# A change to a kernel

A Trainium2 kernel in raw Bass. Each change is traced through the code before it is run; then its result is given, and at the end why.

## The inputs

From the reference program:

~~~python
kernel_name = 'mk_recurrent_d2_jaxref_r8_51aa2b'
~~~

The reference program's inputs, by name, type and shape:

~~~text
L0_attn_inputs: float32 [16, 512, 128]
L0_attn_Wq: float32 [1024, 128]
L0_attn_Wk: float32 [256, 128]
L0_attn_Wv: float32 [256, 128]
L0_attn_Wo: float32 [128, 1024]
L0_attn_q_norm_w: float32 [64]
L0_attn_k_norm_w: float32 [64]
L0_ffn_router_weight: float32 [16, 128]
L0_ffn_e_bias: float32 [16]
L0_ffn_gate_w: float32 [16, 64, 128]
L0_ffn_up_w: float32 [16, 64, 128]
L0_ffn_down_w: float32 [16, 128, 64]
L0_ffn_sh_gate_w: float32 [128, 128]
L0_ffn_sh_up_w: float32 [128, 128]
L0_ffn_sh_down_w: float32 [128, 128]
L1_attn_ln1_g: float32 [128]
L1_attn_ln1_b: float32 [128]
L1_attn_wq: float32 [128, 128]
L1_attn_bq: float32 [128]
L1_attn_wk: float32 [128, 128]
L1_attn_bk: float32 [128]
L1_attn_wv: float32 [128, 128]
L1_attn_bv: float32 [128]
L1_attn_wproj: float32 [128, 128]
L1_attn_bproj: float32 [128]
L1_attn_ln2_g: float32 [128]
L1_attn_ln2_b: float32 [128]
L1_attn_w1: float32 [128, 512]
L1_attn_b1: float32 [512]
L1_attn_w2: float32 [512, 128]
L1_attn_b2: float32 [128]
L1_ffn_w_gate: float32 [352, 128]
L1_ffn_w_up: float32 [352, 128]
L1_ffn_w_down: float32 [128, 352]
~~~

## The kernel

This version passes the check below. Parts that the changes do not touch are left out, as marked.

~~~python
import numpy as np
import concourse.bass as bass
from concourse import mybir
from contextlib import ExitStack
F = mybir.dt.float32
R = mybir.dt.float32r
I32 = mybir.dt.int32
ACT = mybir.ActivationFunctionType
ALU = mybir.AluOpType
AX = mybir.AxisListType
B, S, HID = 16, 512, 128
P = 128
NT = S // P
H, KV, DH = 16, 4, 64
REP = H // KV
GH = REP + 1
GW = (REP + 2) * DH
E, K, G, TG, IM = 16, 4, 4, 2, 64
EG = E // G
NCH = E * IM // P
SCALE = 2.5
NH, HD = 16, 8
WIN = 64
QUAD = 4
PAD = WIN // 4
SP_ = S + 2 * PAD
NBLK = S // WIN
NW = 8
QTRS = NW * QUAD
FF = 4 * HID
IF = 352
NQ = IF * NT
BLOCK = 16
FCH = [(0, 128), (128, 128), (256, 96)]
UNITS = H * NT
GU = REP * NT
BIG = 3.0e38
MASKED = -30000.0
BR, BO, BL1 = (0, 1, 2, 3), 4, (5, 6, 7)
class Chain:
    def __init__(self, eng, sem):
        self.eng, self.sem, self.n = eng, sem, 0
    def put(self, ins):
        ins.then_inc(self.sem, 1)
        self.n += 1
    def wait(self):
        self.eng.wait_ge(self.sem, self.n)
    def link(self, ins):
        self.put(ins)
        self.wait()
def evac_on_act(u):
    return u % GU not in (0, 2, 5, 8, 11, 14)
def act_evacs(u):
    return sum(evac_on_act(v) for v in range(u + 1))
def dve_evacs(u):
    return u + 1 - act_evacs(u)
LAG_T, LAG_O = 2, 3
WARM_START, WARM_END = 0, 14
TAIL = UNITS
NORM = TAIL + 2
MOE = {TAIL + 2 + c: c for c in range(NCH + 1)}
NEXT = TAIL + 2 + NCH + 1
PROJ = {GU * (g - 1) + at: NT * g + t for g in range(1, KV) for t, at in enumerate((3, 6, 9, 11))}
PROJ_NEXT = {NEXT + t: NT * KV + t for t in range(NT)}
CTXT = {GU * (g + 1) + 8 + 2 * j: 2 * g + j for g in range(KV - 1) for j in range(2)}
CTXT |= {TAIL + 3: 2 * (KV - 1), TAIL + 4: 2 * KV - 1}
DOWN = {NEXT: (0, 1), NEXT + 1: (2, 3)}
OUTP = {NEXT + 2: (0, 1), NEXT + 3: (2, 3)}
LOGIT = NEXT + 3
ROUTE = (15, 16, 17, 18, 31)
SLOTS_A = NEXT + NT + 3
class Plan:
    def __init__(self, main, ahead):
        self.main, self.ahead = main, ahead
        self.proj = {**(PROJ if main else {}), **(PROJ_NEXT if ahead else {})}
        self.split = {n + 2: p for n, p in self.proj.items()}
        self.turn = {n + (4 if p < NT * KV else 3): p for n, p in self.proj.items()}
        self.before = NT if main else NT * KV
# ... lines 79 to 102 left out
    def bank(self, kind, i):
        return BR[self.uses.index((kind, i)) % len(BR)]
    def tiles(self, p):
        return p + 1 - self.before
    def wait_tile(self, eng, sem, p):
        if self.tiles(p) > 0:
            eng.wait_ge(sem, self.tiles(p))
WINDOWS = 12
FH_PARTS = 2
MID, OVER = "mid", "over"
def wide(ap, n):
    shape = list(ap.shape)
    return ap.unsqueeze(len(shape)).broadcast_to(shape + [n])
def over(ap, n):
    return ap.unsqueeze(1).broadcast_to([ap.shape[0], n, ap.shape[1]])
def build(nc, x, wqkv, wo_t, q_w, k_w, rope_cos, rope_sin, router_t, e_bias, wg_t, wu_t, wd_t,
# ... lines 119 to 121 left out
    def sb(name, shape, dt=F):
        return ctx.enter_context(nc.sbuf_tensor(name, shape, dt))
    with ctx:
        PS = ctx.enter_context(nc.psum_tensor("PS", [P, 8, 512], F))
        WQKV = sb("WQKV", [P, KV, GW]); WO = sb("WO", [P, 8, HID])
        COS = sb("COS", [P, NT, GH, DH]); SIN = sb("SIN", [P, NT, GH, DH])
        ROUT = sb("ROUT", [P, E]); EB = sb("EB", [P, E])
        WG = sb("WG", [P, NCH + 1, P]); WU = sb("WU", [P, NCH + 1, P]); WD = sb("WD", [P, NCH + 1, HID])
        SEL = sb("SEL", [2 * E, NCH, P], R)
        ID = sb("ID", [P, P]); IDR = sb("IDR", [P, P], R)
        WQP = sb("WQP", [P, QUAD, P]); BQP = sb("BQP", [P, QUAD]); WKP = sb("WKP", [P, QUAD, P])
        BKP = sb("BKP", [P, QUAD])
        WVP = sb("WVP", [P, P]); BVP = sb("BVP", [P, P]); WPR = sb("WPR", [P, HID]); BPR = sb("BPR", [P, HID])
        LG1 = sb("LG1", [P, 1]); LB1 = sb("LB1", [P, 1]); LG2 = sb("LG2", [P, 1]); LB2 = sb("LB2", [P, 1])
        W1 = sb("W1", [P, FF]); B1 = sb("B1", [P, 4]); W2 = sb("W2", [P, 4, HID]); B2 = sb("B2", [P, HID])
        BLEND = sb("BLEND", [P, NW, P])
        WFG = sb("WFG", [P, 2 * IF]); WFD = sb("WFD", [P, 3, HID])
        HALF = sb("HALF", [P, 8])
        X = sb("X", [P, NT, HID]); XN = sb("XN", [P, NT, HID]); XNT = sb("XNT", [P, S])
        ST = sb("ST", [P, 2, NT, 6]); MV = sb("MV", [P, 2, NT, 2]); RSTD = sb("RSTD", [P, 2, NT])
        SQ = sb("SQ", [P, 2, GH, DH]); SS = sb("SS", [P, 2, GH]); RS = sb("RS", [P, 2, GH])
        QS = sb("QS", [P, 2, (2 * GH + 1) * DH], R)
        QT = sb("QT", [P, 2, REP, S], R); KT = sb("KT", [P, 2, 2, S], R)
        VE = sb("VE", [P, 2, NT, DH + 1])
        NMX = sb("NMX", [P, UNITS]); REC = sb("REC", [P, H, NT])
        ATT = sb("ATT", [P, 4 * S + 2 * NT * REP * DH + 4 * GH * DH])
# ... lines 148 to 150 left out
        PR = ATT[:, rope:rope + 2 * S].rearrange("p (i s) -> p i s", s=S)
        PT = ATT[:, rope + 2 * S:rope + 4 * S].rearrange("p (i s) -> p i s", s=S)
        CTX = ATT[:, rope + 4 * S:].rearrange("p (i t n) -> p i t n", i=2, t=NT)
        CXT = sb("CXT", [P, 8, S])
        EZ = sb("EZ", [P, NT, E]); SC = sb("SC", [P, NT, E]); SB = sb("SB", [P, NT, E]); CW = EZ
        GA = sb("GA", [P, NT * G, 4]); GM = sb("GM", [P, NT * G, 3])
        GS = sb("GS", [P, NT, 8]); GR = sb("GR", [P, NT, 8]); TOP = sb("TOP", [P, NT, 8])
        MK = sb("MK", [P, NT, E]); MR = GA[:, :, :].rearrange("p (t g) k -> p t (g k)", t=NT)
        DEN = sb("DEN", [P, NT]); C2 = sb("C2", [P, NT, 2 * E], R); CTS = sb("CTS", [2 * E, S], R)
        SG = sb("SG", [P, 2, S]); HH = sb("HH", [P, 2, S])
        GSIL = sb("GSIL", [P, NT, HID]); X1 = sb("X1", [P, NT, HID])
        X1B = sb("X1B", [P, NT, HID]); XN1 = sb("XN1", [P, NT, HID]); XL = sb("XL", [P, NT, HID])
        XLP = sb("XLP", [P, SP_]); QP = sb("QP", [P, QUAD, SP_]); KP = sb("KP", [P, QUAD, SP_])
        VB = [sb(f"VB{i}", [P, NBLK, 8, 18]) for i in range(2)]
        MX1 = sb("MX1", [P, 2, QUAD]); RC1 = sb("RC1", [P, 16])
        WATT = sb("WATT", [P, NW * P + 4 * WIN * QUAD])
        CE = WATT[:, 0:NW * P].rearrange("p (w n) -> p w n", w=NW)
        PX = WATT[:, NW * P:NW * P + 2 * QUAD * WIN].rearrange("p (i a k) -> p i a k", i=2, a=QUAD)
        PTS = WATT[:, NW * P + 2 * QUAD * WIN:].rearrange("p (i j q) -> p i j q", i=2, j=2)
        CT1 = sb("CT1", [P, S]); R2 = sb("R2", [P, NT, HID]); RES = sb("RES", [P, NT, HID])
        HT0 = sb("HT0", [P, S]); FH = sb("FH", [P, NT, IF])
        XQT, S1, OUT = HT0, RES, X1B
        GT = QP[:, :, PAD:PAD + S]
        HC = [ATT[:, rope + c * S:rope + (c + 1) * S] for c in range(NCH)] + [QP[:, 3, PAD:PAD + S]]
        TG1 = [WATT[:, NQ:NQ + S], XLP[:, PAD:PAD + S]]
        QA = WATT[:, 0:NQ].rearrange("p (t n) -> p t n", t=NT)
        QB = KP[:, :, PAD:PAD + IF]
        AM, QSC, QIV = (XL[:, i, 0:NQ // BLOCK].rearrange("p (t b) -> p t b", t=NT) for i in range(3))
        FHT = GT[:, 0:3, :]
        WRAW = ATT[:, 0:6 * P + IF]
        SELF = CXT[0:2 * E, 0:2, :].rearrange("p a (c n) -> p (a c) n", n=P)
        QW = CXT[:, 2, 0:2 * DH].rearrange("p (c d) -> p c d", c=2)
        KW = CXT[:, 3, 0:2 * DH].rearrange("p (c d) -> p c d", c=2)
        names = """loaded w_ready w_psum w_dve w_pool stored
            x_loaded x_again dchain pchain
            ln_var ln_rstd ln_done xt_psum xt_ready logit_psum logit_exp
            proj_psum v_ready sumsq rope_parts rstd_qk qn_ready hi_ready lo_ready
            queries_psum queries_copied keys_psum keys_copied
            s_psum neg_max exp_done pt_psum pt_by_act pt_by_dve pv_psum ctx_ready ctxt_psum ctxt_ready attn_psum
            comb_ready comb_psum comb_t gate_psum up_psum expand_psum silu_done up_used h_ready moe_psum
            moe_silu x1_ready
            x1_taken ln_var1 ln_rstd1 ln_done1 xn1_ready res_ready xl_psum xlp_ready
            q1_psum k1_psum q1_ready k1_ready v1_psum v1_ready
# ... lines 194 to 196 left out
            fd_psum fd_tanh out_ready out_free""".split()
        sems = {n: ctx.enter_context(nc.semaphore(n)) for n in names}
        s = type("Sems", (), sems)
        def quantise(dv, ch, x, parts=1):
            k, n = x.shape[1], x.shape[2]
            nb = n // BLOCK
            am, qsc, qiv = (q[:, 0:k, 0:nb] for q in (AM, QSC, QIV))
            v, m = QB[:, 0:k, 0:n], QA[:, 0:k, 0:n]
            blk = lambda ap: ap.rearrange("p t (b k) -> p t b k", k=BLOCK)
            cuts = [slice(k * i // parts, k * (i + 1) // parts) for i in range(parts)]
            for c in cuts:
                ch.link(dv.tensor_reduce(am[:, c], blk(x[:, c]), AX.X, ALU.max, apply_absolute_value=True))
                if c.stop < k:
                    yield
            ch.link(dv.tensor_scalar(qsc, am, 1.0 / 6.0, 1e-12, ALU.mult, ALU.max))
            ch.link(dv.reciprocal(qiv, qsc))
            ch.link(dv.tensor_scalar(qiv, qiv, 1.0 - 2.0 ** -23, None, ALU.mult))
            yield
            for c in cuts:
                ch.link(dv.tensor_tensor(blk(v[:, c]), blk(x[:, c]), wide(qiv[:, c], BLOCK), ALU.mult))
                yield
            for c in cuts:
                ch.link(dv.tensor_scalar(m[:, c].bitcast(I32), v[:, c].bitcast(I32), 0x7F800000, None,
                                         ALU.bitwise_and))
                ch.link(dv.tensor_scalar(m[:, c], m[:, c], 1.0, 1.5 * 2.0 ** 22, ALU.max, ALU.mult))
                yield
            for op in (ALU.add, ALU.subtract):
                for c in cuts:
                    ch.link(dv.tensor_tensor(v[:, c], v[:, c], m[:, c], op))
                    yield
            for c in cuts:
                ch.link(dv.tensor_tensor(blk(x[:, c]), blk(v[:, c]), wide(qsc[:, c], BLOCK), ALU.mult))
                if c.stop < k:
                    yield
        def q_steps(parts):
            return 6 * parts - 1
        with nc.Block() as block:
# ... lines 234 to 258 left out
            @block.gpsimd
            def _(pool):
                pool.memset(WRAW, 0.0).then_inc(s.w_pool, 1)
                pool.memset(HALF[:, :], -0.5)
                for pads in (XLP, QP[:, 0, :], QP[:, 1, :], QP[:, 2, :], QP[:, 3, :],
# ... lines 264 to 268 left out
                for i in range(2):
                    pool.memset(VB[i][:, :, :, :], 0.0).then_inc(s.pchain, 1)
                pool.wait_ge(s.pchain, 2)
                for i in range(2):
                    pool.memset(VB[i][0:WIN, :, :, HD:HD + 1], 1.0)
                    pool.memset(VB[i][WIN:P, :, :, 2 * HD + 1:2 * HD + 2], 1.0)
            @block.vector
            def _(dv):
# ... lines 277 to 286 left out
                for raw in (WRAW[:, 0:3 * P].rearrange("p (c n) -> p c n", c=3),
                            WRAW[:, 3 * P:6 * P].rearrange("p (c n) -> p c n", c=3),
                            WRAW[:, 6 * P:6 * P + IF].unsqueeze(1)):
                    for _ in quantise(dv, ch, raw):
                        pass
                dv.sem_inc(s.w_dve, 1)
                for k in range(3):
# ... lines 294 to 300 left out
            def _(pe):
                pe.wait_ge(s.w_dve, 1)
                for k in range(2):
                    for c, (a, n) in enumerate(FCH):
                        last = pe.transpose(PS[:, k, a:a + n], WRAW[0:n, (3 * k + c) * P:(3 * k + c + 1) * P],
                                            ID[0:n, 0:n])
                    last.then_inc(s.w_psum, 1)
                for c, (a, n) in enumerate(FCH):
                    last = pe.transpose(PS[0:n, 2, c * P:(c + 1) * P], WRAW[:, 6 * P + a:6 * P + a + n], ID[:, :])
                last.then_inc(s.w_psum, 1)
# ... lines 311 to 313 left out
        def clear():
            nc.sync.sem_clear(range(body_sems[0].num, body_sems[-1].num + 1))
            nc.all_engine_barrier(sem_only=True)
        clear()
        def both(layer0, layer1):
            n = 0
            while layer0 is not None or layer1 is not None:
                said = next(layer0, OVER) if layer0 is not None else OVER
                if said == OVER:
                    layer0 = None
                windows = layer1 is not None and 0 <= n - WINDOWS < QTRS + 2
                if said == MID and not windows:
                    next(layer0)
                if layer1 is not None:
                    said1 = next(layer1, OVER)
                    if said == MID and windows:
                        next(layer0)
                    if said1 == MID:
                        next(layer1)
                    if said1 == OVER:
                        layer1 = None
                n += 1
        def one_pass(b0, b1_, nxt):
            plan = Plan(b0 is not None, nxt is not None)
            with nc.Block() as block:
# ... lines 339 to 362 left out
                def _(pool):
                    ch = Chain(pool, s.pchain)
                    def rstd(dst, src, scale, eps):
                        ch.link(pool.tensor_scalar(dst, src, scale, eps, ALU.mult, ALU.add))
                        return pool.tensor_tensor(dst, dst, HALF[:, 0:dst.shape[1]], ALU.pow)
                    def layer0():
                        for n in range(SLOTS_A):
                            if plan.ahead and n == NORM:
                                pool.wait_ge(s.ln_var, 1)
                                rstd(RSTD[:, 0, :], MV[:, 0, :, 1], 1.0, 1e-5).then_inc(s.ln_rstd, 1)
                            if n in plan.proj:
                                p = plan.proj[n]
                                i = p % 2
                                pool.wait_ge(s.sumsq, plan.tiles(p))
                                plan.wait_tile(pool, s.qn_ready, p - 2)
                                rstd(RS[:, i, :], SS[:, i, :], 1.0 / DH, 1e-6).then_inc(s.rstd_qk, 1)
                                pool.wait_ge(s.rope_parts, plan.tiles(p))
                                ch.link(pool.tensor_tensor(T1[:, i, :, :], T1[:, i, :, :], T2[:, i, :, :], ALU.add))
                                pool.wait_ge(s.rstd_qk, plan.tiles(p))
                                pool.tensor_tensor(T1[:, i, :, :], T1[:, i, :, :], wide(RS[:, i, :], DH), ALU.mult)\
                                    .then_inc(s.qn_ready, 1)
                            yield
                    def layer1():
                        def ln_rstd(k):
                            pool.wait_ge(s.ln_var1, k + 1)
                            if k >= 1:
                                pool.wait_ge(s.ln_done1, k)
                            rstd(RSTD[:, 1, :], MV[:, 1, :, 1], 1.0, 1e-5).then_inc(s.ln_rstd1, 1)
                        ln_rstd(0)
                        pool.wait_ge(s.out_free, 1)
                        pool.tensor_copy(X1B[:, :, :], X1[:, :, :]).then_inc(s.x1_taken, 1)
                        yield
                        yield
                        pool.wait_ge(s.ln_done1, 1)
                        ln_rstd(1)
                        pool.tensor_tensor(RES[:, :, :], XN1[:, :, :], over(BPR[:, :], NT), ALU.add)\
                            .then_inc(s.res_ready, 1)
                        yield
                        for _ in range(WINDOWS - 3):
                            yield
                        for q in range(QTRS + 2):
                            yield
                        yield
                        ln_rstd(2)
                        yield
                        pool.wait_ge(s.ln_done1, 3)
                        pool.tensor_tensor(R2[:, :, :], R2[:, :, :], over(B2[:, :], NT), ALU.add)\
                            .then_inc(s.res2_ready, 1)
                        yield
                    both(layer0() if b0 is not None or nxt is not None else None, layer1() if b1_ is not None else None)
                @block.scalar
                def _(act):
                    def layer0():
                        for n in range(SLOTS_A):
                            if plan.ahead and n == NEXT:
                                act.wait_ge(s.xt_psum, 1)
                                if plan.main:
                                    act.wait_ge(s.up_psum, NCH + 1)
                                act.activation(XNT[:, :], PS[:, plan.bank("xn", 0), :], ACT.Copy).then_inc(s.xt_ready, 1)
                            if n in plan.split:
                                p = plan.split[n]
# ... lines 424 to 430 left out
                            if n in plan.proj:
# ... lines 432 to 439 left out
                                if g >= 2 and plan.main:
                                    act.wait_ge(s.pv_psum, GU * (g - 1))
                                act.activation(VE[:, g % 2, p % NT, 0:DH], PS[:, bank, GH * DH:GW], ACT.Copy)\
                                    .then_inc(s.v_ready, 1)
# ... lines 444 to 457 left out
                            if n in plan.turn:
# ... lines 459 to 461 left out
                                if g >= 2 and plan.main:
                                    act.wait_ge(s.s_psum, GU * (g - 1))
                                act.activation(QT[:, g % 2, :, t * P:(t + 1) * P],
                                               PS[:, plan.bank("queries", p), :].rearrange("p (h s) -> p h s", h=REP),
                                               ACT.Copy).then_inc(s.queries_copied, 1)
                                act.wait_ge(s.keys_psum, plan.tiles(p))
                                act.activation(KT[:, g % 2, :, t * P:(t + 1) * P],
                                               PS[:, plan.bank("keys", p), 0:2 * P].rearrange("p (h s) -> p h s", h=2),
                                               ACT.Copy).then_inc(s.keys_copied, 1)
                            if plan.main and n == TAIL + 1:
                                act.wait_ge(s.comb_psum, 1)
                                act.activation(CTS[:, :], PS[0:2 * E, plan.bank("weights", 0), :], ACT.Copy)\
                                    .then_inc(s.comb_t, 1)
                            if plan.main and n in CTXT:
                                k = CTXT[n]
# ... lines 477 to 479 left out
                            if plan.main and n in MOE:
                                c = MOE[n]
                                act.wait_ge(s.gate_psum, c + 1)
                                if c >= 2:
                                    act.wait_ge(s.up_used, c - 1)
                                act.activation(SG[:, c % 2, :], PS[:, plan.bank("gate", c), :], ACT.Silu)\
                                    .then_inc(s.silu_done, 1)
                            if plan.main and n == NEXT + 2:
                                act.wait_ge(s.moe_psum, 1)
                                act.activation(GSIL[:, :, :], PS[:, plan.bank("routed", 0), :]
                                               .rearrange("p (t h) -> p t h", t=NT), ACT.Silu).then_inc(s.moe_silu, 1)
# ... lines 491 to 495 left out
                            yield
                    def layer1():
                        b0_, b1b, b2_ = BL1
                        for _ in range(5):
                            yield
                        act.wait_ge(s.xl_psum, 1)
                        act.activation(XLP[:, PAD:PAD + S], PS[:, b0_, :], ACT.Identity, scale=LG1[:, 0:1],
# ... lines 503 to 511 left out
                        for q in range(QTRS + 2):
# ... lines 513 to 516 left out
                            if 0 <= v < QTRS:
# ... lines 518 to 520 left out
                                act.activation(PTS[:, v % 2, :, :],
                                               PS[:, BL1[v % 2], 0:2 * P].rearrange("p (j q) -> p j q", q=P),
                                               ACT.Copy).then_inc(s.p1t_ready, 1)
                            yield
                        act.wait_ge(s.ct1_psum, 1)
                        act.activation(CT1[:, :], PS[:, b0_, :], ACT.Copy).then_inc(s.ct1_ready, 1)
                        yield
                        yield
                        act.wait_ge(s.hl_psum, 1)
                        act.activation(HT0[:, :], PS[:, b2_, :], ACT.Identity, scale=LG2[:, 0:1],
                                       bias=LB2[:, 0:1]).then_inc(s.hl_ready, 1)
# ... lines 532 to 535 left out
                                .then_inc(s.gelu_done, 1)
                            if c % 2 == 1:
                                yield
                        for _ in range(2 + q_steps(1)):
                            yield
                        act.wait_ge(s.xqt_psum, 1)
                        act.activation(XQT[:, :], PS[:, b2_, :], ACT.Copy).then_inc(s.xqt_ready, 1)
                        yield
                        for t in range(NT):
# ... lines 545 to 553 left out
                        for c, (a, n) in enumerate(FCH):
                            act.wait_ge(s.fht_psum, c + 1)
                            act.activation(FHT[0:n, c, :], PS[0:n, BL1[c], :], ACT.Copy).then_inc(s.fht_ready, 1)
                        yield
                        act.wait_ge(s.fd_psum, 1)
# ... lines 559 to 562 left out
                def _(dv):
                    ch = Chain(dv, s.dchain)
                    def stats(layer, src):
                        for t in range(NT):
                            ch.put(dv.bn_stats(ST[:, layer, t, :], src[:, t, :]))
                        ch.wait()
                        for t in range(NT):
                            last = dv.bn_aggr(MV[:, layer, t, :], ST[:, layer, t, :])
                        return last
                    def normed(layer, src, dst):
                        for t in range(NT):
                            last = dv.tensor_scalar(dst[:, t, :], src[:, t, :], MV[:, layer, t, 0:1],
                                                    RSTD[:, layer, t:t + 1], ALU.subtract, ALU.mult)
                        return last
                    def mark_top(vals, marked, keep):
                        for t in range(NT):
                            ch.put(dv.max(TOP[:, t, :], vals[:, t, :]))
                        ch.wait()
                        ch.link(dv.memset(TOP[:, :, keep:8], BIG))
                        for t in range(NT):
                            ch.put(dv.match_replace(marked[:, t, :], TOP[:, t, :], vals[:, t, :], -BIG))
                        ch.wait()
# ... lines 585 to 619 left out
                    def layer0():
                        route = routing()
                        for n in range(SLOTS_A):
# ... lines 623 to 664 left out
                            if 0 <= v < UNITS and v % NT == NT - 1:
# ... lines 666 to 672 left out
                                dv.tensor_tensor(CTX[:, g % 2, :, DH * (h % REP):DH * (h % REP + 1)], o[:, :, 0:DH],
                                                 wide(REC[:, h, :], DH), ALU.mult).then_inc(s.ctx_ready, 1)
                            if plan.main and n in ROUTE:
                                next(route, None)
                            if plan.main and n in MOE:
                                c = MOE[n]
                                dv.wait_ge(s.silu_done, c + 1)
                                dv.wait_ge(s.up_psum, c + 1)
                                up = PS[:, plan.bank("up", c), :]
                                if c < NCH:
                                    if c >= 2:
                                        dv.wait_ge(s.h_ready, c - 1)
                                    dv.tensor_tensor(HH[:, c % 2, :], SG[:, c % 2, :], up, ALU.mult)\
                                        .then_inc(s.up_used, 1)
                                    dv.wait_ge(s.up_used, c + 1)
                                    dv.wait_ge(s.expand_psum, c + 1)
                                    dv.tensor_tensor(HC[c], HH[:, c % 2, :], PS[:, plan.bank("expand", c), :],
                                                     ALU.mult).then_inc(s.h_ready, 1)
                                else:
                                    dv.tensor_tensor(HC[c], SG[:, c % 2, :], up, ALU.mult)\
                                        .then_inc(s.h_ready, 1)
                            if plan.main and n == NEXT + 4:
                                dv.wait_ge(s.moe_silu, 1)
                                dv.wait_ge(s.attn_psum, 1)
# ... lines 697 to 702 left out
                    def layer1():
# ... lines 704 to 707 left out
                        dv.wait_ge(s.ln_rstd1, 1)
                        normed(1, X1, XN1).then_inc(s.ln_done1, 1)
                        dv.wait_ge(s.ln_done1, 1)
                        stats(1, XN1).then_inc(s.ln_var1, 1)
                        yield
                        yield
                        dv.wait_ge(s.ln_rstd1, 2)
                        normed(1, XN1, XL).then_inc(s.ln_done1, 1)
                        yield
                        yield
                        for a in range(QUAD):
                            dv.wait_ge(s.q1_psum, a + 1)
                            dv.tensor_scalar(QP[:, a, PAD:PAD + S], PS[:, b1b, :], BQP[:, a:a + 1], HD ** -0.5,
                                             ALU.add, ALU.mult).then_inc(s.q1_ready, 1)
                            yield
                        for par in range(2):
# ... lines 724 to 730 left out
                                    .unsqueeze(1).broadcast_to([WIN, NBLK, 8, HD]), ALU.add)
                            last.then_inc(s.v1_ready, 1)
                            yield
                        for q in range(QTRS + 2):
                            w, i = q // QUAD, q % 2
                            if q < QTRS:
                                sc = PS[:, BL1[i], 0:QUAD * WIN].rearrange("p (a k) -> p a k", k=WIN)
# ... lines 738 to 757 left out
                            if v >= 0 and v % QUAD == QUAD - 1:
                                dv.wait_ge(s.o1_psum, v + 1)
                                o = PS[:, b2_, 0:8 * 18].rearrange("p (j d) -> p j d", d=9)
                                ch.link(dv.reciprocal(RC1[:, :], o[:, :, HD]))
                                dv.tensor_tensor(CE[:, v // QUAD, :].rearrange("p (j d) -> p j d", d=HD),
                                                 o[:, :, 0:HD], wide(RC1[:, :], HD), ALU.mult).then_inc(s.ce_ready, 1)
                            yield
                        yield
                        dv.wait_ge(s.out1_psum, 1)
                        dv.wait_ge(s.res_ready, 1)
                        dv.tensor_tensor(R2[:, :, :], PS[:, b1b, :].rearrange("p (t h) -> p t h", t=NT), RES[:, :, :],
                                         ALU.add).then_inc(s.r2_ready, 1)
                        dv.wait_ge(s.r2_ready, 1)
                        stats(1, R2).then_inc(s.ln_var1, 1)
                        yield
                        dv.wait_ge(s.ln_rstd1, 3)
                        normed(1, R2, XL).then_inc(s.ln_done1, 1)
                        for _ in range(4):
                            yield
                        dv.wait_ge(s.ff2_psum, 1)
                        dv.wait_ge(s.res2_ready, 1)
                        dv.tensor_tensor(S1[:, :, :], PS[:, b1b, :].rearrange("p (t h) -> p t h", t=NT), R2[:, :, :],
                                         ALU.add).then_inc(s.s1_ready, 1)
                        yield
                        yield from quantise(dv, ch, XN1[:, :, :])
                        dv.sem_inc(s.xq_ready, 1)
                        yield
                        for t in range(NT):
                            i = t % 2
# ... lines 787 to 791 left out
                            dv.scalar_tensor_tensor(FH[:, t, :], FH[:, t, :], 0.5, PS[:, b1b, 0:IF],
                                                    ALU.mult, ALU.mult).then_inc(s.fh_ready, 1)
                            yield
                        dv.wait_ge(s.fh_ready, NT)
                        yield from quantise(dv, ch, FH[:, :, :], FH_PARTS)
                        dv.sem_inc(s.fh_quant, 1)
                        yield
                        yield
# ... lines 800 to 810 left out
                def _(pe):
                    def turn(bank, src):
                        for t in range(NT):
                            last = pe.transpose(PS[:, bank, t * P:(t + 1) * P], src[:, t, :], ID[:, :])
                        return last
                    def keep_warm(n):
                        for _ in range(n):
                            pe.matmul(PS[:, BL1[2], :], QT[:, 1, 0, 0:P], KT[:, 1, 0, :], start=True, stop=True)
                    def freed(kind, i):
                        if kind == "scores":
                            pe.wait_ge(s.exp_done, i + 1)
                        elif kind == "probs":
                            copied(i)
                        elif kind == "proj":
                            pe.wait_ge(s.rope_parts, plan.tiles(i))
                        elif kind == "gate":
                            pe.wait_ge(s.silu_done, i + 1)
                        elif kind == "up" and i == NCH:
                            pe.wait_ge(s.h_ready, NCH + 1)
                        elif kind == "up":
                            pe.wait_ge(s.up_used, i + 1)
                        elif kind == "xn":
                            pe.wait_ge(s.xt_ready, 1)
                        elif kind == "logits":
                            pe.wait_ge(s.logit_exp, 1)
                        elif kind == "queries":
                            pe.wait_ge(s.queries_copied, plan.tiles(i))
                        elif kind == "keys":
                            pe.wait_ge(s.keys_copied, plan.tiles(i))
                        elif kind == "context":
                            pe.wait_ge(s.ctxt_ready, i + 1)
                        elif kind == "weights":
                            pe.wait_ge(s.comb_t, 1)
                        elif kind == "expand":
                            pe.wait_ge(s.h_ready, i + 1)
                        elif kind == "routed":
                            pe.wait_ge(s.moe_silu, 1)
                    def copied(v):
                        if evac_on_act(v):
                            pe.wait_ge(s.pt_by_act, act_evacs(v))
                        else:
                            pe.wait_ge(s.pt_by_dve, dve_evacs(v))
                    def take(kind, i):
                        at = plan.uses.index((kind, i))
                        if at >= len(BR):
                            freed(*plan.uses[at - len(BR)])
                        return BR[at % len(BR)]
                    def layer0():
                        for n in range(SLOTS_A):
                            if n in plan.proj:
# ... lines 861 to 865 left out
                                pe.matmul(PS[:, bank, 0:GW], XNT[:, t * P:(t + 1) * P], WQKV[:, g % KV, :],
                                          start=True, stop=True).then_inc(s.proj_psum, 1)
                            u = n if plan.main else -LAG_O - 1
                            if 0 <= u < UNITS:
# ... lines 870 to 877 left out
                                pe.matmul(PS[:, bank, :], q, KT[:, g % 2, 1, :], start=False, stop=True)\
                                    .then_inc(s.s_psum, 1)
                                if u == 1:
                                    keep_warm(WARM_START)
                            yield MID
                            v = u - LAG_T
                            if 0 <= v < UNITS:
# ... lines 885 to 919 left out
                            if plan.main and n == TAIL + 1:
                                pe.wait_ge(s.comb_ready, 1)
                                bank = take("weights", 0)
                                for t in range(NT):
                                    last = pe.transpose(PS[0:2 * E, bank, t * P:(t + 1) * P].bitcast(R),
                                                        C2[:, t, :], IDR[:, :])
                                last.then_inc(s.comb_psum, 1)
                            if plan.main and n in CTXT:
                                k = CTXT[n]
# ... lines 929 to 935 left out
                            if plan.main and n in MOE:
                                c = MOE[n]
                                bank = take("gate", c)
                                pe.matmul(PS[:, bank, :], WG[:, c, :], XNT[:, :], start=True, stop=True)\
                                    .then_inc(s.gate_psum, 1)
                                bank = take("up", c)
                                pe.matmul(PS[:, bank, :], WU[:, c, :], XNT[:, :], start=True, stop=True)\
                                    .then_inc(s.up_psum, 1)
                                if c < NCH:
                                    pe.wait_ge(s.comb_t, 1)
                                    bank = take("expand", c)
                                    pe.matmul(PS[:, bank, :], SEL[:, c, :], CTS[:, :], start=True, stop=True)\
                                        .then_inc(s.expand_psum, 1)
                            if plan.ahead and n == NEXT - 1:
                                pe.wait_ge(s.ln_done, 1)
                                turn(take("xn", 0), XN).then_inc(s.xt_psum, 1)
                            if plan.main and n in DOWN:
                                if n == NEXT:
                                    pe.wait_ge(s.h_ready, NCH + 1)
                                    take("routed", 0)
                                for t in DOWN[n]:
                                    for c in range(NCH + 1):
# ... lines 958 to 960 left out
                                if n == NEXT + 1:
                                    last.then_inc(s.moe_psum, 1)
                            if plan.main and n in OUTP:
                                if n == NEXT + 2:
# ... lines 965 to 979 left out
                            yield
                    def layer1():
                        b0_, b1b, b2_ = BL1
                        for _ in range(5):
                            yield
                        pe.wait_ge(s.ln_done1, 2)
                        turn(b0_, XL).then_inc(s.xl_psum, 1)
# ... lines 987 to 1061 left out
                            last = pe.matmul(PS[:, b1b, t * P:(t + 1) * P], CT1[:, t * P:(t + 1) * P], WPR[:, :],
                                             start=True, stop=True)
                        last.then_inc(s.out1_psum, 1)
                        yield
                        pe.wait_ge(s.ln_done1, 3)
                        turn(b2_, XL).then_inc(s.hl_psum, 1)
                        yield
# ... lines 1069 to 1083 left out
                                                 W2[:, c, :], start=(c == 0), stop=(c == 3))
                        last.then_inc(s.ff2_psum, 1)
                        yield
                        for _ in range(q_steps(1)):
                            yield
                        pe.wait_ge(s.xq_ready, 1)
                        turn(b2_, XN1).then_inc(s.xqt_psum, 1)
                        yield
                        for t in range(NT):
# ... lines 1093 to 1118 left out
                        yield
                    both(layer0() if b0 is not None or nxt is not None else None, layer1() if b1_ is not None else None)
                    if plan.main:
                        keep_warm(WARM_END)
            clear()
        one_pass(None, None, 0)
        one_pass(0, None, 1)
# ... lines 1126 to 1189 left out
_ORDER = """x wqkv wo_t q_w k_w rope_cos rope_sin router_t e_bias wg_t wu_t wd_t sel_in ident_in wqp bqp wkp bkp
wvp bvp wproj bproj ln1g ln1b ln2g ln2b w1 b1 w2 b2 w_gate w_up w_down blend""".split()
def kernel(**inputs):
# ... lines 1193 to 1195 left out
    data = {**layout(inputs), **constants()}
    arrays, args = {}, []
    for name in _ORDER:
        a = np.ascontiguousarray(data[name])
        arrays[f"in_{name}"] = a
        args.append(nc.dram_tensor(f"in_{name}", a.shape, mybir.dt.from_np(a.dtype), kind="ExternalInput").ap())
    out = nc.dram_tensor("out_0", (B, S, HID), F, kind="ExternalOutput").ap()
# ... lines 1203 to 1206 left out
~~~

## The check

Each version is built for the chip and then run in the instruction-level simulator with its race detector on. The run must end, and the outputs must be finite and agree with the reference within bounds. A version can fail by a data race, a semaphore race, a deadlock, NaN or inf, wrong values, a read of memory that it has not written, or a refusal by the build. The simulator fills memory that was never written with NaN and refuses most reads of bytes that still belong to an earlier tile. The race detector takes semaphore waits and drains, with what follows from them, as order. Queue order serves between TensorE's matmuls and transposes, except in the row-tile case below; on another engine it does not order a compute instruction's write after an earlier compute instruction's read, whatever the distance. It also counts as data races, when nothing orders them, two engines on one PSUM bank and 32-partition quadrant, reads included; two matmuls from different row tiles of one tiling mode into one bank and quadrant; and two Pool instructions in which different Q7 cores both read or both write the same 16 partitions, the cores being counted from each operand's start partition. A wait on an engine's compute instruction covers its earlier compute instructions. Most reads of SBUF or PSUM bytes last written under another tensor's name are refused, padding included.

## Change 1, to the kernel above

~~~diff
--- before.py
+++ after.py
@@ -49,13 +49,13 @@
         self.put(ins)
         self.wait()
 def evac_on_act(u):
-    return u % GU not in (0, 2, 5, 8, 11, 14)
+    return u % GU not in (0, 2, 5, 8, 11, 14) or u >= DVE_EVACS
 def act_evacs(u):
     return sum(evac_on_act(v) for v in range(u + 1))
 def dve_evacs(u):
     return u + 1 - act_evacs(u)
 LAG_T, LAG_O = 2, 3
-WARM_START, WARM_END = 0, 14
+WARM_START, WARM_END = 0, 8
 TAIL = UNITS
 NORM = TAIL + 2
 MOE = {TAIL + 2 + c: c for c in range(NCH + 1)}
@@ -107,7 +107,9 @@
     def wait_tile(self, eng, sem, p):
         if self.tiles(p) > 0:
             eng.wait_ge(sem, self.tiles(p))
-WINDOWS = 12
+WINDOWS = 13
+XQ_AT = (9, 10, 13, 14, 25, 26)
+DVE_EVACS = 56
 FH_PARTS = 2
 MID, OVER = "mid", "over"
 def wide(ap, n):
@@ -177,6 +179,7 @@
         QB = KP[:, :, PAD:PAD + IF]
         AM, QSC, QIV = (XL[:, i, 0:NQ // BLOCK].rearrange("p (t b) -> p t b", t=NT) for i in range(3))
         FHT = GT[:, 0:3, :]
+        EXPD = [t[:, :, :].rearrange("p t h -> p (t h)") for t in (GSIL, R2)]
         WRAW = ATT[:, 0:6 * P + IF]
         SELF = CXT[0:2 * E, 0:2, :].rearrange("p a (c n) -> p (a c) n", n=P)
         QW = CXT[:, 2, 0:2 * DH].rearrange("p (c d) -> p c d", c=2)
@@ -187,7 +190,7 @@
             proj_psum v_ready sumsq rope_parts rstd_qk qn_ready hi_ready lo_ready
             queries_psum queries_copied keys_psum keys_copied
             s_psum neg_max exp_done pt_psum pt_by_act pt_by_dve pv_psum ctx_ready ctxt_psum ctxt_ready attn_psum
-            comb_ready comb_psum comb_t gate_psum up_psum expand_psum silu_done up_used h_ready moe_psum
+            comb_ready comb_psum comb_t gate_psum up_psum expand_psum silu_done up_used weights_copied h_ready shared_ready moe_psum
             moe_silu x1_ready
             x1_taken ln_var1 ln_rstd1 ln_done1 xn1_ready res_ready xl_psum xlp_ready
             q1_psum k1_psum q1_ready k1_ready v1_psum v1_ready
@@ -197,11 +200,11 @@
             fd_psum fd_tanh out_ready out_free""".split()
         sems = {n: ctx.enter_context(nc.semaphore(n)) for n in names}
         s = type("Sems", (), sems)
-        def quantise(dv, ch, x, parts=1):
+        def quantise(dv, ch, x, va, ma, parts=1):
             k, n = x.shape[1], x.shape[2]
             nb = n // BLOCK
             am, qsc, qiv = (q[:, 0:k, 0:nb] for q in (AM, QSC, QIV))
-            v, m = QB[:, 0:k, 0:n], QA[:, 0:k, 0:n]
+            v, m = va[:, 0:k, 0:n], ma[:, 0:k, 0:n]
             blk = lambda ap: ap.rearrange("p t (b k) -> p t b k", k=BLOCK)
             cuts = [slice(k * i // parts, k * (i + 1) // parts) for i in range(parts)]
             for c in cuts:
@@ -287,7 +290,7 @@
                 for raw in (WRAW[:, 0:3 * P].rearrange("p (c n) -> p c n", c=3),
                             WRAW[:, 3 * P:6 * P].rearrange("p (c n) -> p c n", c=3),
                             WRAW[:, 6 * P:6 * P + IF].unsqueeze(1)):
-                    for _ in quantise(dv, ch, raw):
+                    for _ in quantise(dv, ch, raw, QB, QA):
                         pass
                 dv.sem_inc(s.w_dve, 1)
                 for k in range(3):
@@ -381,6 +384,12 @@
                                 pool.wait_ge(s.rstd_qk, plan.tiles(p))
                                 pool.tensor_tensor(T1[:, i, :, :], T1[:, i, :, :], wide(RS[:, i, :], DH), ALU.mult)\
                                     .then_inc(s.qn_ready, 1)
+                            if plan.main and n in MOE and MOE[n] < NCH:
+                                c = MOE[n]
+                                pool.wait_ge(s.up_used, c + 1)
+                                pool.wait_ge(s.weights_copied, c + 1)
+                                pool.tensor_tensor(HC[c], HH[:, c % 2, :], EXPD[c % 2], ALU.mult)\
+                                    .then_inc(s.h_ready, 1)
                             yield
                     def layer1():
                         def ln_rstd(k):
@@ -402,6 +411,7 @@
                             yield
                         for q in range(QTRS + 2):
                             yield
+                        yield
                         yield
                         ln_rstd(2)
                         yield
@@ -484,6 +494,12 @@
                                     act.wait_ge(s.up_used, c - 1)
                                 act.activation(SG[:, c % 2, :], PS[:, plan.bank("gate", c), :], ACT.Silu)\
                                     .then_inc(s.silu_done, 1)
+                                if c < NCH:
+                                    act.wait_ge(s.expand_psum, c + 1)
+                                    if c >= 2:
+                                        act.wait_ge(s.h_ready, c - 1)
+                                    act.activation(EXPD[c % 2], PS[:, plan.bank("expand", c), :], ACT.Copy)\
+                                        .then_inc(s.weights_copied, 1)
                             if plan.main and n == NEXT + 2:
                                 act.wait_ge(s.moe_psum, 1)
                                 act.activation(GSIL[:, :, :], PS[:, plan.bank("routed", 0), :]
@@ -496,7 +512,7 @@
                             yield
                     def layer1():
                         b0_, b1b, b2_ = BL1
-                        for _ in range(5):
+                        for _ in range(6):
                             yield
                         act.wait_ge(s.xl_psum, 1)
                         act.activation(XLP[:, PAD:PAD + S], PS[:, b0_, :], ACT.Identity, scale=LG1[:, 0:1],
@@ -524,8 +540,8 @@
                             yield
                         act.wait_ge(s.ct1_psum, 1)
                         act.activation(CT1[:, :], PS[:, b0_, :], ACT.Copy).then_inc(s.ct1_ready, 1)
-                        yield
-                        yield
+                        for _ in range(4):
+                            yield
                         act.wait_ge(s.hl_psum, 1)
                         act.activation(HT0[:, :], PS[:, b2_, :], ACT.Identity, scale=LG2[:, 0:1],
                                        bias=LB2[:, 0:1]).then_inc(s.hl_ready, 1)
@@ -536,7 +552,7 @@
                                 .then_inc(s.gelu_done, 1)
                             if c % 2 == 1:
                                 yield
-                        for _ in range(2 + q_steps(1)):
+                        for _ in range(2):
                             yield
                         act.wait_ge(s.xqt_psum, 1)
                         act.activation(XQT[:, :], PS[:, b2_, :], ACT.Copy).then_inc(s.xqt_ready, 1)
@@ -684,13 +700,9 @@
                                         dv.wait_ge(s.h_ready, c - 1)
                                     dv.tensor_tensor(HH[:, c % 2, :], SG[:, c % 2, :], up, ALU.mult)\
                                         .then_inc(s.up_used, 1)
-                                    dv.wait_ge(s.up_used, c + 1)
-                                    dv.wait_ge(s.expand_psum, c + 1)
-                                    dv.tensor_tensor(HC[c], HH[:, c % 2, :], PS[:, plan.bank("expand", c), :],
-                                                     ALU.mult).then_inc(s.h_ready, 1)
                                 else:
                                     dv.tensor_tensor(HC[c], SG[:, c % 2, :], up, ALU.mult)\
-                                        .then_inc(s.h_ready, 1)
+                                        .then_inc(s.shared_ready, 1)
                             if plan.main and n == NEXT + 4:
                                 dv.wait_ge(s.moe_silu, 1)
                                 dv.wait_ge(s.attn_psum, 1)
@@ -713,8 +725,8 @@
                         yield
                         dv.wait_ge(s.ln_rstd1, 2)
                         normed(1, XN1, XL).then_inc(s.ln_done1, 1)
-                        yield
-                        yield
+                        for _ in range(3):
+                            yield
                         for a in range(QUAD):
                             dv.wait_ge(s.q1_psum, a + 1)
                             dv.tensor_scalar(QP[:, a, PAD:PAD + S], PS[:, b1b, :], BQP[:, a:a + 1], HD ** -0.5,
@@ -731,6 +743,8 @@
                                     .unsqueeze(1).broadcast_to([WIN, NBLK, 8, HD]), ALU.add)
                             last.then_inc(s.v1_ready, 1)
                             yield
+                        dv.wait_ge(s.res_ready, 1)
+                        xq = quantise(dv, ch, XN1[:, :, :], R2, HT0[:, :].rearrange("p (t n) -> p t n", t=NT))
                         for q in range(QTRS + 2):
                             w, i = q // QUAD, q % 2
                             if q < QTRS:
@@ -761,7 +775,10 @@
                                 ch.link(dv.reciprocal(RC1[:, :], o[:, :, HD]))
                                 dv.tensor_tensor(CE[:, v // QUAD, :].rearrange("p (j d) -> p j d", d=HD),
                                                  o[:, :, 0:HD], wide(RC1[:, :], HD), ALU.mult).then_inc(s.ce_ready, 1)
-                            yield
+                            if q in XQ_AT and next(xq, OVER) == OVER:
+                                dv.sem_inc(s.xq_ready, 1)
+                            yield
+                        yield
                         yield
                         dv.wait_ge(s.out1_psum, 1)
                         dv.wait_ge(s.res_ready, 1)
@@ -772,15 +789,13 @@
                         yield
                         dv.wait_ge(s.ln_rstd1, 3)
                         normed(1, R2, XL).then_inc(s.ln_done1, 1)
-                        for _ in range(4):
+                        for _ in range(5):
                             yield
                         dv.wait_ge(s.ff2_psum, 1)
                         dv.wait_ge(s.res2_ready, 1)
                         dv.tensor_tensor(S1[:, :, :], PS[:, b1b, :].rearrange("p (t h) -> p t h", t=NT), R2[:, :, :],
                                          ALU.add).then_inc(s.s1_ready, 1)
                         yield
-                        yield from quantise(dv, ch, XN1[:, :, :])
-                        dv.sem_inc(s.xq_ready, 1)
                         yield
                         for t in range(NT):
                             i = t % 2
@@ -793,7 +808,7 @@
                                                     ALU.mult, ALU.mult).then_inc(s.fh_ready, 1)
                             yield
                         dv.wait_ge(s.fh_ready, NT)
-                        yield from quantise(dv, ch, FH[:, :, :], FH_PARTS)
+                        yield from quantise(dv, ch, FH[:, :, :], QB, QA, FH_PARTS)
                         dv.sem_inc(s.fh_quant, 1)
                         yield
                         yield
@@ -813,9 +828,9 @@
                         for t in range(NT):
                             last = pe.transpose(PS[:, bank, t * P:(t + 1) * P], src[:, t, :], ID[:, :])
                         return last
-                    def keep_warm(n):
+                    def keep_warm(n, i):
                         for _ in range(n):
-                            pe.matmul(PS[:, BL1[2], :], QT[:, 1, 0, 0:P], KT[:, 1, 0, :], start=True, stop=True)
+                            pe.matmul(PS[:, BL1[2], :], QT[:, i, 0, 0:P], KT[:, i, 0, :], start=True, stop=True)
                     def freed(kind, i):
                         if kind == "scores":
                             pe.wait_ge(s.exp_done, i + 1)
@@ -826,7 +841,7 @@
                         elif kind == "gate":
                             pe.wait_ge(s.silu_done, i + 1)
                         elif kind == "up" and i == NCH:
-                            pe.wait_ge(s.h_ready, NCH + 1)
+                            pe.wait_ge(s.shared_ready, 1)
                         elif kind == "up":
                             pe.wait_ge(s.up_used, i + 1)
                         elif kind == "xn":
@@ -842,7 +857,7 @@
                         elif kind == "weights":
                             pe.wait_ge(s.comb_t, 1)
                         elif kind == "expand":
-                            pe.wait_ge(s.h_ready, i + 1)
+                            pe.wait_ge(s.weights_copied, i + 1)
                         elif kind == "routed":
                             pe.wait_ge(s.moe_silu, 1)
                     def copied(v):
@@ -878,7 +893,7 @@
                                 pe.matmul(PS[:, bank, :], q, KT[:, g % 2, 1, :], start=False, stop=True)\
                                     .then_inc(s.s_psum, 1)
                                 if u == 1:
-                                    keep_warm(WARM_START)
+                                    keep_warm(WARM_START, 0)
                             yield MID
                             v = u - LAG_T
                             if 0 <= v < UNITS:
@@ -951,7 +966,8 @@
                                 turn(take("xn", 0), XN).then_inc(s.xt_psum, 1)
                             if plan.main and n in DOWN:
                                 if n == NEXT:
-                                    pe.wait_ge(s.h_ready, NCH + 1)
+                                    pe.wait_ge(s.h_ready, NCH)
+                                    pe.wait_ge(s.shared_ready, 1)
                                     take("routed", 0)
                                 for t in DOWN[n]:
                                     for c in range(NCH + 1):
@@ -980,7 +996,7 @@
                             yield
                     def layer1():
                         b0_, b1b, b2_ = BL1
-                        for _ in range(5):
+                        for _ in range(6):
                             yield
                         pe.wait_ge(s.ln_done1, 2)
                         turn(b0_, XL).then_inc(s.xl_psum, 1)
@@ -1062,7 +1078,8 @@
                             last = pe.matmul(PS[:, b1b, t * P:(t + 1) * P], CT1[:, t * P:(t + 1) * P], WPR[:, :],
                                              start=True, stop=True)
                         last.then_inc(s.out1_psum, 1)
-                        yield
+                        for _ in range(3):
+                            yield
                         pe.wait_ge(s.ln_done1, 3)
                         turn(b2_, XL).then_inc(s.hl_psum, 1)
                         yield
@@ -1084,8 +1101,6 @@
                                                  W2[:, c, :], start=(c == 0), stop=(c == 3))
                         last.then_inc(s.ff2_psum, 1)
                         yield
-                        for _ in range(q_steps(1)):
-                            yield
                         pe.wait_ge(s.xq_ready, 1)
                         turn(b2_, XN1).then_inc(s.xqt_psum, 1)
                         yield
@@ -1119,7 +1134,7 @@
                         yield
                     both(layer0() if b0 is not None or nxt is not None else None, layer1() if b1_ is not None else None)
                     if plan.main:
-                        keep_warm(WARM_END)
+                        keep_warm(WARM_END, 1)
             clear()
         one_pass(None, None, 0)
         one_pass(0, None, 1)
~~~

### Trace

1. Hunks in order.
- `evac_on_act` gains `or u >= DVE_EVACS` (56); WARM_END 14→8.
- WINDOWS 12→13; new XQ_AT and DVE_EVACS.
- EXPD views GSIL and R2 as two [128, 512] buffers.
- New semaphores `weights_copied`, `shared_ready`.
- `quantise` takes scratch `va`, `ma`; the weight and FH calls pass QB, QA.
- Pool takes over the HC[c] product for c < 8; one more Pool yield.
- ACT copies the expand bank to EXPD[c % 2]; its yields are retimed.
- DVE drops the product and two waits; HC[8] signals `shared_ready`.
- DVE yields are retimed; XN1 is quantised inside the windows with R2 and HT0 as scratch; `xq_ready` moves there.
- `keep_warm` gains a K/Q index; the `freed` rules for up 8 and expand change.
- PE yields are retimed, DOWN waits change, and `q_steps(1)` yields go.

2. Evacuation. DVE_EVACS is bound below the function but read only at call time, so the name resolves. For u = 56..63 all copies go to ACT. `copied(v)` uses the same predicate and counts, so dve_evacs stops growing and no wait asks for a DVE copy that never comes. The emission sites are left out; the shared predicate is what the printed lines show.

3. Slots. NCH = 8, TAIL = 64, MOE runs at n = 66..74, NEXT = 75. With QTRS = 32 the windows are slots 13..46. Pool reaches `ln_rstd(2)` after two more yields, slot 49, and DVE's R2/stats falls at 49 likewise. ACT does CT1 at 47 and, after 4 yields, HT0 at 51. DVE normalises R2 at 50; PE's `turn(b2_, XL)` with two extra yields falls at 51. S1 is at 50 + 5 = 55, and DVE's FH loop is at 57. No engine waits within its queue on something placed behind a wait on itself.

4. Quantise step count. With parts=1 there are yields after qiv, v, m, add and subtract: 5. The sixth `next` ends the generator and returns OVER. XQ_AT has six entries, all below 34, so `xq_ready` is raised once, at q = 26 (slot 39), after the final `ch.link` wait.

5. Does early quantising destroy an XN1 still needed? Pool reads XN1 for RES; `dv.wait_ge(s.res_ready, 1)` precedes. DVE's own read into XL is covered by the first `ch.link` wait, long before XN1 is rewritten. Later printed readers want the quantised XN1 only.

6. AM, QSC and QIV live in XL, which PE transposes at slot 6. DVE has waited for `q1_psum`, issued later by PE; the Trainium skill's tensor page says matmuls complete in program order, so the transposes have finished. The values take k = 4 by nb = 8, inside XL.

7. HT0 as `ma`: each element is written by the bitwise_and before it is read, under HT0's own name. ACT overwrites HT0 at slot 51 after `hl_psum`, which PE issues after `ln_done1` 3, a later DVE instruction. R2 as `va` is rewritten at slot 49 by DVE itself, with the chain waits between. Shapes [128, 4, 128] agree with XN1. Both closed.

8. EXPD[1] = R2 against layer 1. DVE's last R2 read is S1, slot 55; ACT writes R2 first at n = 67. ACT waits `expand_psum` 2. PE before it took up(1); counting gate0, up0, expand0, context, gate1, up1 over four banks, up1 waits on up0, hence `up_used` 1, a DVE instruction of slot 66 behind S1. Pool's B2 add reached S1 through `res2_ready`. Plan's use list is left out; this count takes the order of `take` calls. Ordered.

9. EXPD reuse. ACT c = 2 waits `h_ready` 1, c = 3 waits 2: Pool has read the same half. GSIL becomes the routed result at NEXT + 2 after `moe_psum`, which follows PE's `h_ready` 8. Bytes are written before Pool reads them through `weights_copied` c + 1, under the same tensor names.

10. HC on Pool. Operands HH, EXPD and ATT are all SBUF, so Pool's lack of a PSUM port does not matter. HC[0..1] cover PR, HC[2..3] PT, HC[4..7] CTX. Pool's wait for `weights_copied` c + 1 implies `expand_psum` c + 1, hence PE's earlier transposes and PV matmuls: PV 63 is at n = 66, before HC[2] at 68; CTXT reads end at 68, before HC[6] at 72. HH is rewritten only after `h_ready` c − 1, SG only after `up_used` c − 1.

11. Semaphore counts. h_ready now has one incrementer, Pool, reaching 8; DOWN asks `NCH`. HC[8] gives `shared_ready` 1, asked by both DOWN and `freed` for up 8. The expand bank is freed by `weights_copied` i + 1. DVE reads only up, ACT only gate and expand, in successive rotating banks. Nothing else relied on DVE's removed `expand_psum` wait: DVE no longer touches that bank or HC[c].

12. Deadlock at MOE? c = 0: PE issues gate, up, expand; ACT silu then copy; DVE HH; Pool product. c = 2: DVE needs h_ready 1 from Pool's n = 66, ACT needs up_used 1. All are earlier trips. PE's expand3 waits on up2 = `up_used` 3, which needs only h_ready 1 and silu 3. No cycle.

13. What did the old late `xq_ready` cover? It came after S1, so PE's wait implied that S1 had read b1b. Now it is raised at slot 39. Bank b2 for `turn(b2_, XN1)`: ff2 consumes all four gelu results, whose ACT reads are therefore done, provided its left-out wait asks for them. Bank b1b: the FH loop's product reads `PS[:, b1b, 0:IF]`, so PE writes b1b at slot 57 while S1 reads it at 55. Does PE wait for S1? The printed XQT path involves only PE and ACT, and in the last pass, `one_pass(None, B - 1, None)`, there is no layer 0 whose neg_max path could reach S1 on DVE. Only `s1_ready` would close this, and PE's loop lines are left out. S1 does raise that semaphore separately from `xq_ready`, so a waiter exists as a possibility, not as a printed line. The question stays open.

14. `keep_warm(WARM_START, 0)` issues nothing; the end call keeps index 1 with 8 matmuls.

15. Weighing. Every printed new access is closed; the riskiest is ACT's write to R2 through EXPD[1], closed by `up_used` under up1's bank take. The one exposure is b1b after S1, which would be a PSUM race if the left-out loop lacks a wait on `s1_ready`. The separate semaphore and the consistent retiming favour a pass, with a data race the main alternative.

Verdict before the run: it passes the check (chance of passing: 66 in 100).

### Result

The version passed the check.

## Why change 1 passed

A near version read memory that it had not written, or went out of bounds:

~~~text
RuntimeError: Attempt to read data for sbuf tensor QT (id: 48) accessed memory that's uninitialized
~~~

From that version to this one (the hunks that bear on the fault; 25 others are left out):

~~~diff
--- before.py
+++ after.py
@@ -56,5 +56,5 @@
     return u + 1 - act_evacs(u)
 LAG_T, LAG_O = 2, 3
-WARM_START, WARM_END = 8, 14
+WARM_START, WARM_END = 0, 8
 TAIL = UNITS
 NORM = TAIL + 2
@@ -814,7 +829,7 @@
                             last = pe.transpose(PS[:, bank, t * P:(t + 1) * P], src[:, t, :], ID[:, :])
                         return last
-                    def keep_warm(n):
+                    def keep_warm(n, i):
                         for _ in range(n):
-                            pe.matmul(PS[:, BL1[2], :], QT[:, 1, 0, 0:P], KT[:, 1, 0, :], start=True, stop=True)
+                            pe.matmul(PS[:, BL1[2], :], QT[:, i, 0, 0:P], KT[:, i, 0, :], start=True, stop=True)
                     def freed(kind, i):
                         if kind == "scores":
@@ -879,5 +894,5 @@
                                     .then_inc(s.s_psum, 1)
                                 if u == 1:
-                                    keep_warm(WARM_START)
+                                    keep_warm(WARM_START, 0)
                             yield MID
                             v = u - LAG_T
@@ -1120,5 +1135,5 @@
                     both(layer0() if b0 is not None or nxt is not None else None, layer1() if b1_ is not None else None)
                     if plan.main:
-                        keep_warm(WARM_END)
+                        keep_warm(WARM_END, 1)
             clear()
         one_pass(None, None, 0)
~~~

It holds because no warm-up matmul reads `QT[:, 1]` before that half is filled. In the near version `WARM_START` was 8, and at u = 1 PE ran `keep_warm(WARM_START)`, whose operands were fixed: `QT[:, 1, 0, 0:P]` and `KT[:, 1, 0, :]`.

The first call, `one_pass(None, None, 0)`, projects only tiles 16 to 19 (`PROJ_NEXT`). With four tiles to a group they are group 4, which ACT copies into half `g % 2` = 0. Group 1's first projection is at slot 3 and its copy to half 1 at slot 7 (`n + 4`), so at slot 1 nobody has written half 1. That fits the message, which names `QT` as uninitialized. No other line printed in that diff names `QT`; 25 hunks are left out.

Two lines now prevent it: `WARM_START, WARM_END = 0, 8` makes the start loop empty, and `keep_warm(WARM_START, 0)` would name the filled half. The closing `keep_warm(WARM_END, 1)` reads half 1 after layer 0, when groups 1 and 3 have been copied. The rule, that memory must be written before it is read, comes from the check and the message. A start count of 8 with index 0 is not run.

On a chip. No chip run of this version is shown, and a pass in the simulator leaves that open.

The trace in hindsight. The forecast was right. Step 14 met the near fault's line: `keep_warm(WARM_START, 0)` "issues nothing". It did not ask who writes half 1 before the closing call. Steps 8 to 12 close the new Pool and ACT path.

False words: step 12, "needs only h_ready 1 and silu 3"; DVE's trip 2 also waits `up_psum` 3, which PE issues earlier, so no cycle results. Step 13, "involves only PE and ACT"; `turn(b2_, XN1)` also waits `xq_ready`, raised by DVE at slot 39.

Step 13's doubt about bank b1b after S1 rested on left-out PE lines; the run reported no race there, which settles it for the checker alone. Steps 2 and 8 also leaned on left-out lines.

To carry over. When a warm-up matmul reads real buffers, find the first write of the exact half it names, and compare that slot with the slot of the call, in the first pass.
